# A change to a kernel

A Trainium2 kernel in raw Bass. Each change is traced through the code before it is run; then its result is given, and at the end why.

## The inputs

From the reference program:

~~~python
kernel_name = 'mk_gnn_preln_d4_gnn_r32_f25be0'
~~~

The reference program's inputs, by name, type and shape:

~~~text
x: float32 [50000, 64]
src: int32 [50000]
dst: int32 [50000]
edge_attr_64: float32 [50000, 64]
L0_gnn_W_self0: float32 [64, 64]
L0_gnn_W_neigh0: float32 [64, 64]
L0_gnn_b0: float32 [64]
L0_gnn_W_self1: float32 [64, 64]
L0_gnn_W_neigh1: float32 [64, 64]
L0_gnn_b1: float32 [64]
L1_gnn_l1_wq: float32 [64, 128]
L1_gnn_l1_bq: float32 [128]
L1_gnn_l1_wk: float32 [64, 128]
L1_gnn_l1_bk: float32 [128]
L1_gnn_l1_wv: float32 [64, 128]
L1_gnn_l1_bv: float32 [128]
L1_gnn_l1_ws: float32 [64, 64]
L1_gnn_l1_bs: float32 [64]
L1_gnn_l2_wq: float32 [64, 128]
L1_gnn_l2_bq: float32 [128]
L1_gnn_l2_wk: float32 [64, 128]
L1_gnn_l2_bk: float32 [128]
L1_gnn_l2_wv: float32 [64, 128]
L1_gnn_l2_bv: float32 [128]
L1_gnn_l2_ws: float32 [64, 64]
L1_gnn_l2_bs: float32 [64]
L2_gnn_W1: float32 [128, 64]
L2_gnn_b1: float32 [128]
L2_gnn_W2: float32 [128, 128]
L2_gnn_b2: float32 [128]
L2_gnn_W3: float32 [64, 128]
L2_gnn_b3: float32 [64]
L3_gnn_W_m1: float32 [192, 64]
L3_gnn_b_m1: float32 [64]
L3_gnn_W_m2: float32 [64, 64]
L3_gnn_b_m2: float32 [64]
L3_gnn_W_u1: float32 [64, 64]
L3_gnn_b_u1: float32 [64]
L3_gnn_W_u2: float32 [64, 64]
L3_gnn_b_u2: float32 [64]
L3_gnn_ln_gamma: float32 [64]
L3_gnn_ln_beta: float32 [64]
~~~

## The kernel

This version passes the check below. Parts that the changes do not touch are left out, as marked.

~~~python
import concourse.bass as bass
from concourse import mybir
from contextlib import ExitStack
N = 50000
E = 50000
D = 64
DH = 128
NT = 100
W = 128
T = N // NT
G = 5
GROUPS = T // G
HI, LO = 20, 25
HB = 8
CH = 125
EPAD = 391 * W + W
# ... lines 17 to 23 stand in the diff
ALU = mybir.AluOpType
ACT = mybir.ActivationFunctionType
AX = mybir.AxisListType.X
LN = "red cen sq var ln rstd nrm "
CONV = ("oh he tr_h ht tr_o oht mm_g gt exp_g prod dot tr_a fwd seg sub exp tr_p wm agg den rec state_in state tr ct mm ")
PASS_STAGES = {
    0: LN,
    1: "oh agg deg max rec ev state tr ct mm out",
    2: "oh agg ev state tr ct mm xadd " + LN,
    3: CONV + "out",
    4: CONV + "xadd rsc " + LN,
# ... lines 35 to 42 stand in the diff
         7: "idx hs x", 8: "idx hs ea x"}
STORES = {0: "a", 1: "a", 2: "a b", 3: "a", 4: "a b", 5: "a", 6: "a", 7: "a b c", 8: "b"}
EDGE_PASSES = range(1, 9)
def rank(table, p, name):
    return sum(name in table[q].split() for q in range(p))
def start(p, name):
    return 2 + (GROUPS + 2 * (name == "oh")) * rank(PASS_STAGES, p, name)
# ... lines 50 to 63 left out
def build(nc, a, out):
    ctx = ExitStack()
    with ctx:
# ... lines 67 to 126 left out
        u1b = sb("u1b", [64, 1])
# ... lines 128 to 132 left out
        oh = sb("oh", [128, 2, G, NT])
# ... lines 134 to 154 left out
        z1, z2 = (sb(f"z{k}", [128, 2, G * D]) for k in (1, 2))
        sg = sb("sg", [128, 2, G, 65])
        uz, ue = (sb(f"u{k}", [64, 2, G * NT]) for k in "ze")
# ... lines 158 to 161 left out
        xrow = sb("xrow", [2 * G, W], I32)
        xrf = sb("xrf", [2 * G, W])
# ... lines 164 to 189 left out
        P = ctx.enter_context(nc.psum_tensor("psum_all", [128, 8 * 512], F32))
        def pb(k, cols=512, off=0):
            return P[:, k * 512 + off:k * 512 + off + cols]
# ... lines 193 to 196 left out
        S = {n: sem(f"st_{n}") for n in NAMES}
# ... lines 198 to 206 left out
        s_ea = sem("edge_features_padded")
# ... lines 208 to 224 left out
        baton = {p: sem(f"baton{p}") for p in EDGE_PASSES}
        SELF = {1: Ht[0], 2: Ht[1], 3: Ht[2], 4: Ht[3], 5: Ht[4], 6: Ht[5], 7: Ht[6], 8: Ht[7]}
        TABLE = dict(SELF)
        TABLE[8] = Ht[8]
        XIN = {0: a["x"], 2: a["x"], 4: X1, 7: X2, 8: X3}
# ... lines 230 to 244 stand in the diff
            with eng.If(xmaxc > W):
                if prepare is not None:
                    prepare()
                    hold(eng)
# ... lines 249 to 254 left out
        def at(eng, xb, k):
            return eng.snap(xb, min_val=1, max_val=1 << 30) + k
        block = ctx.enter_context(nc.Block())
        @block.sync
        def _(sp):
# ... lines 260 to 290 left out
            sp.dma_start(u1b[:, :], a["L3_gnn_b_u1"].rearrange("(n o) -> n o", o=1)).then_inc(s_load, 16)
# ... lines 292 to 312 left out
            sp.dma_start(eapad[0:E, :].rearrange("(p t) f -> p (t f)", p=80),
                         a["edge_attr_64"].rearrange("(p t) f -> p (t f)", p=80)).then_inc(s_ea, 16)
# ... lines 315 to 326 left out
            for p in range(NPASS):
# ... lines 328 to 331 left out
                if p == 8:
                    sp.wait_ge(s_ea, 16)
                names = LOADS[p].split()
                with sp.Fori(0, GROUPS // 2) as i:
# ... lines 336 to 342 left out
                    for par in range(2):
# ... lines 344 to 358 left out
                        if "ea" in names:
                            sp.wait_ge(S["tr_e"], before(p, "tr_e", g, par))
# ... lines 361 to 364 left out
                        if "x" in names:
                            reader = "cen" if p == 0 else "xadd"
                            sp.wait_ge(S[reader], before(p, reader, g, par))
                            sp.dma_start(xres[:, par, :, :], tiles_of(XIN[p])[:, tile0, :]).then_inc(L["x"][par], 16)
                    if p:
                        for par in range(2):
                            def body(j):
                                sp.wait_ge(baton[p], at(sp, xb, 0))
                                hold(sp)
                                loads = 0
                                for u in range(G):
# ... lines 376 to 381 left out
                                    if p in (3, 4):
                                        for h in range(2):
                                            sp.dma_start(xrow[h * G + u:h * G + u + 1, :],
# ... lines 385 to 388 left out
                                        sp.dma_start(xea[:, u, :], eapad[bass.ds(s1, W), :]).then_inc(x_in, 16)
                                        loads += 1
                                sp.reg_add(xin, xin, 16 * loads)
                                sp.wait_ge(x_in, sp.snap(xin, min_val=1, max_val=1 << 30))
# ... lines 393 to 400 stand in the diff
            def const(ins):
                nonlocal k
                k += 1
# ... lines 404 to 413 left out
            const(nc.gpsimd.affine_select(out=ident[:, :], in_=ident[:, :], compare_op=ALU.not_equal, fill=1.0, base=0,
# ... lines 415 to 427 left out
            const(nc.gpsimd.memset(xflag[:, :, :], -BIG))
            const(nc.gpsimd.memset(flagw[:, :, :, :], -BIG))
# ... lines 430 to 448 left out
            for p in range(1, NPASS):
# ... lines 450 to 454 left out
                with pool.Fori(0, GROUPS // 2) as i:
# ... lines 456 to 465 left out
                    for par in range(2):
                        def body(j):
                            pool.wait_ge(baton[p], at(pool, xb, 1))
# ... lines 469 to 478 left out
        def _(pe):
# ... lines 480 to 564 left out
            for p in range(1, NPASS):
                pass_written(pe, p - 1)
                pe.reg_mov(xb, 1)
                with pe.Fori(0, GROUPS // 2) as i:
                    g = i * 2
                    xmaxc = pe.value_load(maxc[0:1, bass.ds(i, 1)], min_val=0, max_val=E)
                    def need(name, par):
                        pe.wait_ge(S[name], done(p, name, g, par))
                    def freed(name, par):
                        pe.wait_ge(S[name], before(p, name, g, par))
# ... lines 575 to 601 left out
                    if p in (1, 2):
# ... lines 603 to 609 left out
                        for par in range(2):
                            need("ct", par)
                            freed("out" if p == 1 else "xadd", par)
                            bias = brow[f"s{p - 1}"][0:1, :, :].rearrange("p u f -> p (u f)")
# ... lines 614 to 619 left out
                    elif p == 5:
# ... lines 621 to 627 left out
                        for par in range(2):
                            need("ct", par)
                            freed("out", par)
                            bias = brow["g1"][0:1, :, :].rearrange("p u f -> p (u f)")
# ... lines 632 to 638 left out
                    elif p == 6:
                        for par in range(2):
# ... lines 641 to 644 left out
                            ins.then_inc(S["tr"], 1)
# ... lines 646 to 649 left out
                        for par in range(2):
# ... lines 651 to 654 left out
                            ins.then_inc(S["mm2"], 1)
                    elif p == 7:
                        for par in range(2):
# ... lines 658 to 662 left out
                            ins.then_inc(S["tr"], 1)
# ... lines 664 to 671 left out
                    elif p in (3, 4):
                        l = p - 3
                        end = "out" if p == 3 else "xadd"
                        for par in range(2):
# ... lines 676 to 680 left out
                            ins.then_inc(S["tr_h"], 1)
                        for par in range(2):
# ... lines 683 to 685 left out
                            turn_onehots(4 * par, oh[:, par, :, :]).then_inc(S["tr_o"], 1)
# ... lines 687 to 705 left out
                        for par in range(2):
                            need("wm", par)
                            q = 4 * par
                            weighted_sums(q, par, oh[:, par, :, :]).then_inc(S["agg"], 1)
                            def prepare():
                                pe.wait_ge(baton[p], at(pe, xb, 1))
                                hold(pe)
                                turn_rows(q, par, flags[:, par, 1, :]).then_inc(baton[p], 1)
                                pe.wait_ge(baton[p], at(pe, xb, 4))
                                hold(pe)
                                pick(q, oh[:, par, :, :]).then_inc(baton[p], 1)
                            def body(j):
                                pe.wait_ge(baton[p], at(pe, xb, 8))
                                hold(pe)
                                turn_onehots(q, xoh).then_inc(baton[p], 1)
                                pe.wait_ge(baton[p], at(pe, xb, 10))
                                hold(pe)
                                node_to_edge(q, par).then_inc(baton[p], 1)
                                pe.wait_ge(baton[p], at(pe, xb, 13))
                                hold(pe)
                                turn(pb(q, W)[0:2 * G, :], al[:, par, :], ident[:, :]).then_inc(baton[p], 1)
                                pe.wait_ge(baton[p], at(pe, xb, 18))
# ... lines 728 to 730 left out
                                pe.wait_ge(baton[p], at(pe, xb, 20))
# ... lines 732 to 735 left out
                                pe.wait_ge(baton[p], at(pe, xb, 24))
# ... lines 737 to 739 left out
                        for par in range(2):
                            need("state", par)
                            for u in range(G):
                                ins = turn(pb(4 * par, NT, u * NT), c128[:, par, u, :], ident[0:NT, 0:NT])
                            ins.then_inc(S["tr"], 1)
                        for par in range(2):
                            need("ct", par)
# ... lines 747 to 752 left out
                    else:
                        for par in range(2):
                            pe.wait_ge(L["hs"][par], loaded(p, "hs", g))
                            freed("pre", par)
                            for u in range(G):
                                ins = turn(pb(4 * par, NT, u * NT)[0:65, :], hs66[:, par, u, 0:65], ident[0:NT, 0:NT])
# ... lines 759 to 765 stand in the diff
                            for u in range(G):
                                ins = mm(pb(4 * par + 1, D, u * D)[0:NT, :], hT[0:65, par, u * NT:(u + 1) * NT],
                                         m1w[:, 1, :], start=True, stop=True)
                            ins.then_inc(S["mm_y"], 1)
                        for par in range(2):
                            pe.wait_ge(L["ea"][par], 5 * loaded(p, "ea", g))
                            need("oht", par)
                            hold(pe)
                            turn_features(4 * par, ea[:, par, :, :]).then_inc(S["tr_e"], 1)
                        for par in range(2):
                            pe.wait_ge(gathered[par], gathered_at(p, g))
                            need("yt", par)
                            need("et", par)
                            messages(4 * par, par, m65[:, par, :, :]).then_inc(S["mm_z"], 1)
                        for par in range(2):
                            q = 4 * par
                            need("silu", par)
                            message_sums(q, par, oh[:, par, :, :]).then_inc(S["agg"], 1)
                            def body(j):
                                pe.wait_ge(baton[p], at(pe, xb, 5))
                                hold(pe)
                                turn_onehots(q, xoh).then_inc(baton[p], 1)
                                pe.wait_ge(baton[p], at(pe, xb, 7))
                                hold(pe)
                                turn_features(q, xea).then_inc(baton[p], 1)
# ... lines 791 to 797 stand in the diff
                        for par in range(2):
                            need("state", par)
                            for u in range(G):
                                ins = turn(pb(4 * par + 2, NT, u * NT)[0:65, :], c65[:, par, u, :], ident[0:NT, 0:NT])
                            ins.then_inc(S["tr"], 1)
                        for par in range(2):
                            need("ct", par)
                            mm(pb(4 * par + 3, G * NT)[0:D, :], mu[:, :], ctb[0:65, par, :], start=True, stop=True)\
                                .then_inc(S["mm"], 1)
                        for par in range(2):
                            need("usilu", par)
# ... lines 809 to 811 left out
                            ins.then_inc(S["mm2"], 1)
        @block.scalar
        def _(act):
            fn = nc.scalar.activation
# ... lines 816 to 821 left out
            for n in ACT_STAGES.split():
# ... lines 823 to 826 left out
            for p in range(NPASS):
# ... lines 828 to 830 left out
                if p == 2:
                    fn(dinv[:, :], deg[:, :], ACT.Ln, bias=epsc[0:NT, 1:2]).then_inc(s_act, 1)
                    act.wait_ge(s_act, 1)
                    fn(dinv[:, :], dinv[:, :], ACT.Exp, scale=-0.5).then_inc(s_act, 1)
                with act.Fori(0, GROUPS // 2) as i:
# ... lines 836 to 838 left out
                    def need(name, par):
                        act.wait_ge(S[name], done(p, name, g, par))
                    def freed(name, par):
                        act.wait_ge(S[name], before(p, name, g, par))
# ... lines 843 to 845 left out
                    if p in (1, 2, 5, 6):
                        bank, rows = {1: (1, 128), 2: (1, 128), 5: (1, D), 6: (2, 128)}[p]
                        for par in range(2):
                            need("tr", par)
                            freed("mm", par)
                            fn(ctb[0:rows, par, :], pb(4 * par + bank, G * NT)[0:rows, :], ACT.Copy).then_inc(S["ct"], 1)
                    if p == 1:
                        for par in range(2):
                            need("mm", par)
                            act.wait_ge(ST["a"][par], stored_before(p, "a", g))
                            fn(w3[:, par, :, :], tiles(pb(4 * par + 2, G * D)[0:NT, :], D), ACT.Relu).then_inc(S["out"], 1)
# ... lines 857 to 860 left out
                    if p == 6:
                        for par in range(2):
                            need("mm", par)
                            freed("mm2", par)
                            fn(h6T[:, par, :], pb(4 * par + 3, G * NT), ACT.Relu, bias=g2b[:, 0:1]).then_inc(S["relu"], 1)
                        for par in range(2):
                            store("a", par, w3[:, par, :, :], "out", OUTA[p])
                    if p == 7:
                        for par in range(2):
                            need("sub", par)
                            fn(w1[:, par, :, :], w1[:, par, :, :], ACT.Exp).then_inc(S["exp"], 1)
                    if p in (3, 4):
                        for par in range(2):
                            need("tr_h", par)
                            fn(hT[:, par, :], pb(4 * par, G * NT)[0:66, :], ACT.Copy).then_inc(S["ht"], 1)
                        for par in range(2):
                            need("tr_o", par)
                            fn(ohT[:, par, :], P[0:NT, (4 * par + 2) * 512:(4 * par + 2) * 512 + G * W], ACT.Copy)\
                                .then_inc(S["oht"], 1)
                        for par in range(2):
                            need("mm_g", par)
                            fn(gS[:, par, :, :], two_banks(4 * par, NT, G * 65), ACT.Copy).then_inc(S["gt"], 1)
                        for par in range(2):
                            need("sub", par)
                            fn(rowm[:, par, 3, :], rowm[:, par, 2, :], ACT.Exp).then_inc(S["exp"], 1)
                        for par in range(2):
                            def body(j):
                                act.wait_ge(baton[p], at(act, xb, 9))
                                fn(ohT[:, par, :], P[0:NT, (4 * par + 2) * 512:(4 * par + 2) * 512 + G * W], ACT.Copy)\
                                    .then_inc(baton[p], 1)
                                act.wait_ge(baton[p], at(act, xb, 17))
                                fn(rowm[:, par, 3, :], rowm[:, par, 2, :], ACT.Exp).then_inc(baton[p], 1)
                                act.wait_ge(baton[p], at(act, xb, 31))
                                fn(xs[:, 3:5, :], xs[:, 3:5, :], ACT.Exp).then_inc(baton[p], 1)
                            further(act, p, xb, xmaxc, body)
                        for par in range(2):
                            need("tr", par)
                            fn(ctb[:, par, :], pb(4 * par, G * NT), ACT.Copy).then_inc(S["ct"], 1)
                        if p == 3:
                            for par in range(2):
                                need("mm", par)
                                act.wait_ge(ST["a"][par], stored_before(p, "a", g))
                                fn(w3[:, par, :, :], tiles(pb(4 * par + 1, G * D)[0:NT, :], D), ACT.Copy)\
                                    .then_inc(S["out"], 1)
                                store("a", par, w3[:, par, :, :], "out", OUTA[p])
                    if p == 8:
                        for par in range(2):
                            need("tr_h", par)
                            fn(hT[0:65, par, :], pb(4 * par, G * NT)[0:65, :], ACT.Copy).then_inc(S["ht"], 1)
                        for par in range(2):
                            need("tr_o", par)
                            fn(ohT[:, par, :], P[0:NT, (4 * par + 2) * 512:(4 * par + 2) * 512 + G * W], ACT.Copy)\
                                .then_inc(S["oht"], 1)
                        for par in range(2):
                            need("mm_y", par)
                            fn(ysb[:, par, :], pb(4 * par + 1, G * D)[0:NT, :], ACT.Copy).then_inc(S["yt"], 1)
                        for par in range(2):
                            need("tr_e", par)
# ... lines 919 to 932 stand in the diff
                                fn(ohT[:, par, :], P[0:NT, (4 * par + 2) * 512:(4 * par + 2) * 512 + G * W], ACT.Copy)\
                                    .then_inc(baton[p], 1)
# ... lines 935 to 959 stand in the diff
                    if p in (0, 2, 4, 7, 8):
                        for par in range(2):
                            need("cen", par)
                            fn(w1[:, par, :, :], w0[:, par, :, :], ACT.Square).then_inc(S["sq"], 1)
                        for par in range(2):
                            need("var", par)
                            fn(small[:, par, 2, 0:G], small[:, par, 1, 0:G], ACT.Ln, bias=epsc[0:NT, 0:1], scale=1.0 / D)\
                                .then_inc(S["ln"], 1)
                        for par in range(2):
                            need("ln", par)
                            fn(small[:, par, 3, 0:G], small[:, par, 2, 0:G], ACT.Exp, scale=-0.5).then_inc(S["rstd"], 1)
                    if p in (0, 2, 4, 7):
                        for par in range(2):
                            store("a", par, w3[:, par, :, :], "nrm", OUTA[p])
                    if p == 7:
                        for par in range(2):
                            need("tr", par)
                            freed("mm", par)
                            fn(ctb[0:D, par, :], pb(4 * par + 1, G * NT)[0:D, :], ACT.Copy).then_inc(S["ct"], 1)
                        for par in range(2):
                            need("mm", par)
                            act.wait_ge(ST["c"][par], stored_before(p, "c", g))
                            fn(wc[:, par, :, :], tiles(pb(4 * par + 2, G * D)[0:NT, :], D), ACT.Copy).then_inc(S["out"], 1)
                            store("c", par, wc[:, par, :, :], "out", OUTC[p])
                    if p == 8:
                        for par in range(2):
                            store("b", par, w3[:, par, :, :], "xadd", OUTB[p])
        @block.vector
        def _(dve):
# ... lines 989 to 1028 left out
            v.tensor_tensor(swrow[0:1, :, :], bvrow[0:1, :, 0, :], bvrow[0:1, :, 1, :], ALU.add).then_inc(s_sw, 1)
            dve.wait_ge(s_sw, 1)
            v.tensor_scalar(swrow[0:1, :, :], swrow[0:1, :, :], 0.5, None, ALU.mult).then_inc(w_dve, 1)
# ... lines 1032 to 1040 left out
            v.tensor_scalar(qk[0:65, :, :, :], pb(6, 260)[0:65, :].rearrange("p (l h f) -> p l h f", l=2, h=2),
                            float(D) ** -0.5, None, ALU.mult).then_inc(w_dve, 1)
            v.tensor_copy(mu[:, :], pb(5, D)[0:65, :]).then_inc(w_dve, 1)
            v.tensor_scalar(vw[:, :, :], vw[:, :, :], 0.5, None, ALU.mult).then_inc(w_dve, 1)
# ... lines 1045 to 1085 left out
            for p in range(NPASS):
# ... lines 1087 to 1096 left out
                with dve.Fori(0, GROUPS // 2) as i:
# ... lines 1098 to 1100 left out
                    def need(name, par):
                        dve.wait_ge(S[name], done(p, name, g, par))
                    def freed(name, par):
                        dve.wait_ge(S[name], before(p, name, g, par))
                    def tile0(par):
                        return bass.ds(g * G + par * G, G)
                    def baton_at(n):
                        dve.wait_ge(baton[p], at(dve, xb, n))
# ... lines 1109 to 1118 left out
                    if p == 1:
                        for par in range(2):
# ... lines 1121 to 1129 left out
                                                       by_node(invdeg, tile0(par), D), ALU.mult), "ev")
# ... lines 1131 to 1136 left out
                            state = tiles(xstate[:, 0:G * 65], 65)
# ... lines 1138 to 1153 left out
                            dve.sem_inc(S["state"], 1)
                        next_onehots()
                    if p in (2, 5, 6, 7):
                        width = DH if p == 6 else D
                        scale = invdeg if p == 2 else dinv
                        for par in range(2):
# ... lines 1160 to 1165 left out
                            v.tensor_tensor(into, sums, by_node(scale, tile0(par), width), ALU.mult).then_inc(S["ev"], 1)
                            need("ev", par)
                            def body(j):
# ... lines 1169 to 1175 left out
                                v.tensor_tensor(into, into, xsum, ALU.add).then_inc(baton[p], 1)
                                baton_at(8)
                            further(dve, p, xb, xmaxc, body)
                            dve.sem_inc(S["state"], 1)
                        next_onehots()
                    if p == 5:
                        for par in range(2):
# ... lines 1183 to 1185 left out
                            v.scalar_tensor_tensor(w3b[:, par, :, :], wide, 0.0, by_node(dinv, tile0(par), DH),
                                                   ALU.max, ALU.mult).then_inc(S["out"], 1)
                    if p == 6:
                        for par in range(2):
                            need("mm2", par)
                            dve.wait_ge(ST["a"][par], stored_before(p, "a", g))
                            v.tensor_tensor(w3[:, par, :, :], tiles(pb(4 * par + 2, G * D)[0:NT, :], D),
                                            by_node(dinv, tile0(par), D), ALU.mult).then_inc(S["out"], 1)
                    if p == 7:
                        for par in range(2):
                            v.tensor_tensor(w1[:, par, :, :], c65[:, par, :, 0:D], bias5("g3"), ALU.add).then_inc(S["pre"], 1)
# ... lines 1197 to 1213 left out
                        for par in range(2):
# ... lines 1215 to 1217 left out
                            v.tensor_tensor(w2[:, par, :, :], w0[:, par, :, :], xres[:, par, :, :], ALU.add)\
                                .then_inc(S["xadd"], 1)
                    if p in (3, 4):
# ... lines 1221 to 1234 left out
                        for par in range(2):
                            need("tr_a", par)
                            dve.wait_ge(L["flag"][par], 2 * loaded(p, "flag", g))
                            v.tensor_tensor_scan(rowm[:, par, 0, :], flags[:, par, 0, :], pb(4 * par, W)[0:2 * G, :], -BIG,
                                                 ALU.add, ALU.max).then_inc(S["fwd"], 1)
                        for par in range(2):
                            need("fwd", par)
                            v.tensor_tensor_scan(rowm[:, par, 1, W - 1::-1], flags[:, par, 1, W - 1::-1],
                                                 rowm[:, par, 0, W - 1::-1], -BIG, ALU.add, ALU.max).then_inc(S["seg"], 1)
                        for par in range(2):
                            need("seg", par)
                            v.tensor_tensor(rowm[:, par, 2, :], pb(4 * par, W)[0:2 * G, :], rowm[:, par, 1, :],
                                            ALU.subtract).then_inc(S["sub"], 1)
                        for par in range(2):
                            need("tr_p", par)
                            v.tensor_tensor(pr[:, par, :, :, :], both(m65[:, par, :, :]),
                                            heads(pb(4 * par + 1, 2 * G), 128, 65), ALU.mult).then_inc(S["wm"], 1)
                        for par in range(2):
# ... lines 1253 to 1256 left out
                            need("agg", par)
                            freed("tr", par)
                            v.tensor_scalar(den2, qn[par][:, :, :, D], 1e-16, None, ALU.add).then_inc(S["den"], 1)
# ... lines 1260 to 1262 left out
                            v.tensor_tensor(cview, qn[par][:, :, :, 0:D], heads(den, NT, D), ALU.mult)\
                                .then_inc(S["state_in"], 1)
                            need("state_in", par)
                            state = xstate[:, :].rearrange("p (h u f) -> p h u f", h=2, f=65)
                            xsum = xt[:, :].rearrange("p (h u f) -> p h u f", h=2, f=65)
                            mx = xs[:, 5, :]
                            def node_maxima(into, n):
                                v.tensor_scalar(xcol[:, 0, :], pb(q, 2 * G, 16), -1.0, None, ALU.is_lt).then_inc(baton[p], 1)
                                baton_at(n + 1)
                                v.tensor_tensor(xcol[:, 1, :], pb(q, 2 * G), xcol[:, 0, :], ALU.mult).then_inc(baton[p], 1)
                                baton_at(n + 3)
                                v.tensor_scalar(xs[:, 1, :], pb(q, 2 * G, 48)[0:NT, :], -FLOOR, FLOOR, ALU.mult, ALU.add)\
                                    .then_inc(baton[p], 1)
                                baton_at(n + 4)
                                v.tensor_tensor(into, xs[:, 1, :], pb(q, 2 * G, 32)[0:NT, :], ALU.add).then_inc(baton[p], 1)
                                baton_at(n + 5)
                            def prepare():
                                v.tensor_copy(state, qn[par]).then_inc(baton[p], 1)
                                baton_at(2)
                                node_maxima(mx, 2)
                            def body(j):
# ... lines 1284 to 1294 stand in the diff
                                    .then_inc(baton[p], 1)
                                baton_at(12)
                                v.reduce_sum(al[:, par, :].rearrange("p (h u) -> p h u", h=2), pr[:, par, :, :, :], AX)\
                                    .then_inc(baton[p], 1)
                                baton_at(14)
                                v.tensor_tensor_scan(rowm[:, par, 0, :], xflag[:, 0, :], pb(q, W)[0:2 * G, :], -BIG,
                                                     ALU.add, ALU.max).then_inc(baton[p], 1)
                                baton_at(15)
                                v.tensor_tensor_scan(rowm[:, par, 1, W - 1::-1], xflag[:, 1, W - 1::-1],
                                                     rowm[:, par, 0, W - 1::-1], -BIG, ALU.add, ALU.max)\
                                    .then_inc(baton[p], 1)
                                baton_at(16)
                                v.tensor_tensor(rowm[:, par, 2, :], pb(q, W)[0:2 * G, :], rowm[:, par, 1, :],
                                                ALU.subtract).then_inc(baton[p], 1)
                                baton_at(19)
                                v.tensor_tensor(pr[:, par, :, :, :], both(xm65[:, :, :]), heads(pb(q + 1, 2 * G), 128, 65),
                                                ALU.mult).then_inc(baton[p], 1)
# ... lines 1312 to 1316 left out
                                v.tensor_tensor(xs[:, 3, :], mx, xs[:, 2, :], ALU.subtract).then_inc(baton[p], 1)
                                v.tensor_tensor(xs[:, 4, :], xs[:, 0, :], xs[:, 2, :], ALU.subtract).then_inc(baton[p], 1)
# ... lines 1319 to 1321 left out
                                v.tensor_tensor(state, state, heads(xs[:, 3, :], NT, 65), ALU.mult).then_inc(baton[p], 1)
                                v.tensor_tensor(xsum, xsum, heads(xs[:, 4, :], NT, 65), ALU.mult).then_inc(baton[p], 1)
                                baton_at(35)
                                v.tensor_tensor(state, state, xsum, ALU.add).then_inc(baton[p], 1)
                                baton_at(36)
                                v.tensor_scalar(den2, state[:, :, :, D], 1e-16, None, ALU.add).then_inc(baton[p], 1)
# ... lines 1328 to 1330 left out
                                v.tensor_tensor(cview, state[:, :, :, 0:D], heads(den, NT, D), ALU.mult)\
# ... lines 1332 to 1334 left out
                            dve.sem_inc(S["state"], 1)
                        next_onehots()
                        if p == 4:
                            for par in range(2):
# ... lines 1339 to 1341 left out
                                v.tensor_tensor(w2[:, par, :, :], tiles(pb(4 * par + 1, G * D)[0:NT, :], D),
                                                xres[:, par, :, :], ALU.add).then_inc(S["xadd"], 1)
                    if p == 2:
                        for par in range(2):
                            need("mm", par)
                            dve.wait_ge(L["x"][par], loaded(p, "x", g))
                            dve.wait_ge(ST["b"][par], stored_before(p, "b", g))
                            v.tensor_tensor(w2[:, par, :, :], tiles(pb(4 * par + 2, G * D)[0:NT, :], D),
# ... lines 1350 to 1357 stand in the diff
                                            ALU.mult).then_inc(S["silu"], 1)
                        for par in range(2):
                            q = 4 * par
                            sums = tiles(pb(q, G * 65)[0:NT, :], 65)
                            need("agg", par)
                            freed("tr", par)
                            v.tensor_copy(c65[:, par, :, :], sums).then_inc(S["ev"], 1)
                            need("ev", par)
# ... lines 1366 to 1388 stand in the diff
                            v.tensor_tensor(usT[0:D, par, :], uz[:, par, :], ue[:, par, :], ALU.mult).then_inc(S["usilu"], 1)
                        for par in range(2):
                            need("mm2", par)
                            v.tensor_tensor(w2[:, par, :, :], tiles(pb(4 * par, G * D)[0:NT, :], D),
                                            hs66[:, par, :, 0:D], ALU.add).then_inc(S["pre"], 1)
                    if p in (0, 2, 4, 7, 8):
                        rows = xres if p == 0 else w2
                        for par in range(2):
                            if p == 0:
                                dve.wait_ge(L["x"][par], loaded(p, "x", g))
                            else:
                                need("pre" if p == 8 else "xadd", par)
                            v.reduce_sum(small[:, par, 0, 0:G], rows[:, par, :, :], AX).then_inc(S["red"], 1)
                        for par in range(2):
                            need("red", par)
                            v.scalar_tensor_tensor(w0[:, par, :, :], small5(par, 0, D), -1.0 / D, rows[:, par, :, :],
                                                   ALU.mult, ALU.add).then_inc(S["cen"], 1)
                        for par in range(2):
                            need("sq", par)
                            v.reduce_sum(small[:, par, 1, 0:G], w1[:, par, :, :], AX).then_inc(S["var"], 1)
                        if p == 4:
                            for par in range(2):
                                need("rstd", par)
                                v.tensor_tensor(small[:, par, 3, 0:G], small[:, par, 3, 0:G], dinv[:, tile0(par)],
                                                ALU.mult).then_inc(S["rsc"], 1)
                        for par in range(2):
                            need("rsc" if p == 4 else "rstd", par)
                            if p == 8:
                                v.tensor_tensor(w0[:, par, :, :], w0[:, par, :, :], small5(par, 3, D), ALU.mult)\
                                    .then_inc(S["nrm"], 1)
                            else:
                                dve.wait_ge(ST["a"][par], stored_before(p, "a", g))
                                v.scalar_tensor_tensor(w3[:, par, :, :], w0[:, par, :, :], 0.0, small5(par, 3, D),
                                                       ALU.max, ALU.mult).then_inc(S["nrm"], 1)
                    if p == 8:
                        for par in range(2):
                            need("nrm", par)
                            v.tensor_tensor(w1[:, par, :, :], w0[:, par, :, :], bias5("gamma"), ALU.mult).then_inc(S["gam"], 1)
                        for par in range(2):
                            need("gam", par)
                            v.tensor_tensor(w0[:, par, :, :], w1[:, par, :, :], bias5("beta"), ALU.add).then_inc(S["bet"], 1)
                        for par in range(2):
                            need("bet", par)
                            dve.wait_ge(L["x"][par], loaded(p, "x", g))
                            dve.wait_ge(ST["b"][par], stored_before(p, "b", g))
                            v.tensor_tensor(w3[:, par, :, :], w0[:, par, :, :], xres[:, par, :, :], ALU.add)\
                                .then_inc(S["xadd"], 1)
# ... lines 1436 to 1444 stand in the diff
N_WEIGHT_LOADS = 46
def kernel(**inputs):
    import numpy as _np
    import concourse.bacc as _bacc
# ... lines 1449 to 1460 left out
~~~

## The check

Each version is built for the chip and then run in the instruction-level simulator with its race detector on. The run must end, and the outputs must be finite and agree with the reference within bounds. A version can fail by a data race, a semaphore race, a deadlock, NaN or inf, wrong values, a read of memory that it has not written, or a refusal by the build. The simulator fills memory that was never written with NaN and refuses most reads of bytes that still belong to an earlier tile. The race detector takes semaphore waits and drains, with what follows from them, as order. Queue order serves between TensorE's matmuls and transposes, except in the row-tile case below; on another engine it does not order a compute instruction's write after an earlier compute instruction's read, whatever the distance. It also counts as data races, when nothing orders them, two engines on one PSUM bank and 32-partition quadrant, reads included; two matmuls from different row tiles of one tiling mode into one bank and quadrant; and two Pool instructions in which different Q7 cores both read or both write the same 16 partitions, the cores being counted from each operand's start partition. A wait on an engine's compute instruction covers its earlier compute instructions. Most reads of SBUF or PSUM bytes last written under another tensor's name are refused, padding included.

## Change 1, to the kernel above

~~~diff
--- before.py
+++ after.py
@@ -17,7 +17,6 @@
 PADDST = 1 << 20
 BIG = 1.0e30
 FLOOR = -1.0e29
-ZMIN = -80.0
 F32 = mybir.dt.float32
 BF16 = mybir.dt.bfloat16
 I32 = mybir.dt.int32
@@ -35,8 +34,8 @@
     5: "oh agg ev state tr ct mm out",
     6: "oh agg ev state tr ct mm relu mm2 out",
     7: "oh agg ev state pre max sub exp den rec prob xadd tr ct mm out " + LN,
-    8: "oh tr_h ht tr_o oht mm_y yt tr_e et mm_z clip e1 e2 e3 silu agg ev state tr ct mm "
-       "uclip u1 u2 u3 usilu mm2 pre gam bet xadd " + LN,
+    8: "oh tr_h ht tr_o oht mm_y yt tr_e et mm_z abs e1 e2 lsig e3 silu agg ev state tr ct mm "
+       "ub uabs u1 u2 ulsig u3 usilu mm2 pre gam bet xadd " + LN,
 }
 NAMES = sorted({n for v in PASS_STAGES.values() for n in v.split()})
 LOADS = {0: "x", 1: "idx hs", 2: "idx hs x", 3: "idx hs flag", 4: "idx hs flag x", 5: "idx hs", 6: "idx hs",
@@ -230,15 +229,13 @@
         OUTA = {p: Ht[p] for p in range(8)}
         OUTB = {2: X1, 4: X2, 7: X3, 8: out}
         OUTC = {7: Ht[8]}
-        if NPASS < 9:
-            OUTA[NPASS - 1] = out
         def pass_written(eng, p):
             for n in STORES[p].split():
                 for par in range(2):
                     eng.wait_ge(ST[n][par], 16 + ended(STORES, p, n, 16))
         def hold(eng):
             eng.sem_inc(held, 1)
-        XSTEPS = {1: (1, 11), 2: (0, 8), 3: (7, 39), 4: (7, 39), 5: (0, 8), 6: (0, 8), 7: (0, 8), 8: (0, 17)}
+        XSTEPS = {1: (1, 11), 2: (0, 8), 3: (7, 39), 4: (7, 39), 5: (0, 8), 6: (0, 8), 7: (0, 8), 8: (0, 18)}
         def further(eng, p, xb, xmaxc, body, prepare=None):
             first, each = XSTEPS[p]
             hold(eng)
@@ -393,8 +390,6 @@
                                 sp.sem_inc(baton[p], 1)
                             further(sp, p, xb, xmaxc, body)
             pass_written(sp, NPASS - 1)
-            if NPASS < 9:
-                sp.wait_ge(s_ea, 16)
         @block.gpsimd
         def _(pool):
             k = 0
@@ -759,7 +754,7 @@
                             ins.then_inc(S["tr_h"], 1)
                         for par in range(2):
                             need("oh", par)
-                            freed("uclip", par)
+                            freed("ub", par)
                             turn_onehots(4 * par, oh[:, par, :, :]).then_inc(S["tr_o"], 1)
                         for par in range(2):
                             need("ht", par)
@@ -791,7 +786,7 @@
                                 pe.wait_ge(baton[p], at(pe, xb, 9))
                                 hold(pe)
                                 messages(q, par, xm65).then_inc(baton[p], 1)
-                                pe.wait_ge(baton[p], at(pe, xb, 15))
+                                pe.wait_ge(baton[p], at(pe, xb, 16))
                                 hold(pe)
                                 message_sums(q, par, xoh).then_inc(baton[p], 1)
                             further(pe, p, xb, xmaxc, body)
@@ -919,14 +914,17 @@
                             fn(eT[:, par, :], P[0:D, (4 * par + 2) * 512:(4 * par + 2) * 512 + G * W], ACT.Copy)\
                                 .then_inc(S["et"], 1)
                         for par in range(2):
-                            need("clip", par)
+                            need("mm_z", par)
+                            fn(z1[:, par, :], pb(4 * par + 1, G * D), ACT.Abs).then_inc(S["abs"], 1)
+                        for par in range(2):
+                            need("abs", par)
                             fn(z1[:, par, :], z1[:, par, :], ACT.Exp, scale=-1.0).then_inc(S["e1"], 1)
                         for par in range(2):
                             need("e1", par)
                             fn(z2[:, par, :], z1[:, par, :], ACT.Ln, bias=epsc[:, 1:2]).then_inc(S["e2"], 1)
                         for par in range(2):
-                            need("e2", par)
-                            fn(z1[:, par, :], z2[:, par, :], ACT.Exp, scale=-1.0).then_inc(S["e3"], 1)
+                            need("lsig", par)
+                            fn(z1[:, par, :], z2[:, par, :], ACT.Exp).then_inc(S["e3"], 1)
                         for par in range(2):
                             def body(j):
                                 act.wait_ge(baton[p], at(act, xb, 6))
@@ -935,25 +933,31 @@
                                 act.wait_ge(baton[p], at(act, xb, 8))
                                 fn(eT[:, par, :], P[0:D, (4 * par + 2) * 512:(4 * par + 2) * 512 + G * W], ACT.Copy)\
                                     .then_inc(baton[p], 1)
+                                act.wait_ge(baton[p], at(act, xb, 10))
+                                fn(z1[:, par, :], pb(4 * par + 1, G * D), ACT.Abs).then_inc(baton[p], 1)
                                 act.wait_ge(baton[p], at(act, xb, 11))
                                 fn(z1[:, par, :], z1[:, par, :], ACT.Exp, scale=-1.0).then_inc(baton[p], 1)
                                 act.wait_ge(baton[p], at(act, xb, 12))
                                 fn(z2[:, par, :], z1[:, par, :], ACT.Ln, bias=epsc[:, 1:2]).then_inc(baton[p], 1)
-                                act.wait_ge(baton[p], at(act, xb, 13))
-                                fn(z1[:, par, :], z2[:, par, :], ACT.Exp, scale=-1.0).then_inc(baton[p], 1)
+                                act.wait_ge(baton[p], at(act, xb, 14))
+                                fn(z1[:, par, :], z2[:, par, :], ACT.Exp).then_inc(baton[p], 1)
                             further(act, p, xb, xmaxc, body)
                         for par in range(2):
                             need("tr", par)
                             fn(ctb[0:65, par, :], pb(4 * par + 2, G * NT)[0:65, :], ACT.Copy).then_inc(S["ct"], 1)
                         for par in range(2):
-                            need("uclip", par)
-                            fn(ue[:, par, :], uz[:, par, :], ACT.Exp, scale=-1.0).then_inc(S["u1"], 1)
+                            need("mm", par)
+                            fn(ue[:, par, :], pb(4 * par + 3, G * NT)[0:D, :], ACT.Abs, bias=u1b[:, 0:1])\
+                                .then_inc(S["uabs"], 1)
+                        for par in range(2):
+                            need("uabs", par)
+                            fn(ue[:, par, :], ue[:, par, :], ACT.Exp, scale=-1.0).then_inc(S["u1"], 1)
                         for par in range(2):
                             need("u1", par)
                             fn(ue[:, par, :], ue[:, par, :], ACT.Ln, bias=epsc[0:D, 1:2]).then_inc(S["u2"], 1)
                         for par in range(2):
-                            need("u2", par)
-                            fn(ue[:, par, :], ue[:, par, :], ACT.Exp, scale=-1.0).then_inc(S["u3"], 1)
+                            need("ulsig", par)
+                            fn(ue[:, par, :], ue[:, par, :], ACT.Exp).then_inc(S["u3"], 1)
                     if p in (2, 4, 7):
                         for par in range(2):
                             store("b", par, w2[:, par, :, :], "xadd", OUTB[p])
@@ -1284,11 +1288,11 @@
                                 baton_at(2)
                                 xonehots(par, 2)
                                 baton_at(5)
-                                v.tensor_copy(xrf[:, :], xrow[:, :]).then_inc(baton[p], 1)
+                                v.tensor_scalar(xrf[:, :], xrow[:, :], -BIG, None, ALU.mult).then_inc(baton[p], 1)
                                 baton_at(6)
                                 for s in range(2):
                                     v.tensor_tensor(xflag[:, s, 1 - s:W - s], xrf[:, 1:W], xrf[:, 0:W - 1],
-                                                    ALU.not_equal).then_inc(baton[p], 1)
+                                                    ALU.subtract).then_inc(baton[p], 1)
                                     baton_at(7 + s)
                                 baton_at(11)
                                 v.tensor_tensor(pr[:, par, :, :, :], q2[par], both(xm65[:, :, :]), ALU.mult)\
@@ -1350,8 +1354,9 @@
                                             xres[:, par, :, :], ALU.add).then_inc(S["xadd"], 1)
                     if p == 8:
                         for par in range(2):
-                            need("mm_z", par)
-                            v.tensor_scalar(z1[:, par, :], pb(4 * par + 1, G * D), ZMIN, None, ALU.max).then_inc(S["clip"], 1)
+                            need("e2", par)
+                            v.scalar_tensor_tensor(z2[:, par, :], pb(4 * par + 1, G * D), 0.0, z2[:, par, :],
+                                                   ALU.min, ALU.subtract).then_inc(S["lsig"], 1)
                         for par in range(2):
                             need("e3", par)
                             v.tensor_tensor(sg[:, par, :, 0:D], tiles(pb(4 * par + 1, G * D), D), tiles(z1[:, par, :], D),
@@ -1366,23 +1371,28 @@
                             def body(j):
                                 baton_at(2)
                                 xonehots(par, 2)
-                                baton_at(10)
-                                v.tensor_scalar(z1[:, par, :], pb(q + 1, G * D), ZMIN, None, ALU.max)\
-                                    .then_inc(baton[p], 1)
-                                baton_at(14)
+                                baton_at(13)
+                                v.scalar_tensor_tensor(z2[:, par, :], pb(q + 1, G * D), 0.0, z2[:, par, :],
+                                                       ALU.min, ALU.subtract).then_inc(baton[p], 1)
+                                baton_at(15)
                                 v.tensor_tensor(sg[:, par, :, 0:D], tiles(pb(q + 1, G * D), D), tiles(z1[:, par, :], D),
                                                 ALU.mult).then_inc(baton[p], 1)
-                                baton_at(16)
+                                baton_at(17)
                                 v.tensor_tensor(c65[:, par, :, :], c65[:, par, :, :], sums, ALU.add)\
                                     .then_inc(baton[p], 1)
-                                baton_at(17)
+                                baton_at(18)
                             further(dve, p, xb, xmaxc, body)
                             dve.sem_inc(S["state"], 1)
                         next_onehots()
                         for par in range(2):
                             need("mm", par)
-                            v.tensor_scalar(uz[:, par, :], pb(4 * par + 3, G * NT)[0:D, :], u1b[:, 0:1], ZMIN,
-                                            ALU.add, ALU.max).then_inc(S["uclip"], 1)
+                            u = pb(4 * par + 3, G * NT)[0:D, :]
+                            v.tensor_scalar(uz[:, par, :], u, u1b[:, 0:1], None, ALU.add).then_inc(S["ub"], 1)
+                        for par in range(2):
+                            need("u2", par)
+                            need("ub", par)
+                            v.scalar_tensor_tensor(ue[:, par, :], uz[:, par, :], 0.0, ue[:, par, :],
+                                                   ALU.min, ALU.subtract).then_inc(S["ulsig"], 1)
                         for par in range(2):
                             need("u3", par)
                             freed("mm2", par)
@@ -1436,9 +1446,9 @@
                     hold(dve)
 NPASS = 9
 PE_STAGES = "tr mm mm2 agg tr_h tr_o mm_g exp_g tr_a tr_p mm_y tr_e mm_z"
-ACT_STAGES = "ct out relu exp ht oht gt yt et e1 e2 e3 u1 u2 u3 sq ln rstd"
+ACT_STAGES = "ct out relu exp ht oht gt yt et abs uabs e1 e2 e3 u1 u2 u3 sq ln rstd"
 DVE_STAGES = ("oh he ev state state_in deg max rec den xadd prod dot fwd seg sub wm pre prob rsc red cen var nrm gam bet "
-              "clip silu uclip usilu")
+              "lsig silu ub ulsig usilu")
 POOL_CONSTS = 22
 CNT_DONE, SCOL_DONE, FLAG_DONE, WSF_DONE = 25, 28, 32, 37
 W_DVE = 11
~~~

### Trace

1. The hunks, in order.
- The `ZMIN` constant goes.
- The pass 8 stage names change: `clip` becomes `abs`, `lsig` is added, and `uclip` becomes `ub uabs` plus `ulsig`.
- The `NPASS < 9` branches go, in two places.
- `XSTEPS[8]` goes from 17 to 18.
- PE waits `freed("ub")` in place of `freed("uclip")`, and its overflow wait moves from 15 to 16.
- ACT gains `Abs` reads of bank `4*par+1` into `z1` and of bank `4*par+3` into `ue`. The last `Exp` now waits for `lsig`/`ulsig`.
- The overflow flags of passes 3 and 4 become differences of `-BIG * xrow`.
- DVE replaces the clips with `scalar_tensor_tensor` on `z2` and `ue`, and with a bias add into `uz`.
- The engine stage lists are updated.

2. Do removed names leave a reader? `ZMIN` was used in three DVE clips, and all three are replaced. `NPASS = 9` makes `if NPASS < 9` false both times, so removing those branches takes no live wait away. `S` is built from `NAMES`, which comes from `PASS_STAGES`, so `abs`, `lsig`, `ub`, `uabs` and `ulsig` get semaphores. The stage lists put `abs uabs` with ACT and `lsig ub ulsig` with DVE, which matches the engines that issue them.

3. Is the pass 8 overflow count consistent? After the loads the baton stands at 1, and Pool takes it to 2. `xonehots(par, 2)` is left out, but PE waits for 5 next, as before. The rest runs as follows:
- PE 5→6, ACT 6→7, PE 7→8, ACT 8→9, PE messages 9→10.
- ACT Abs 10→11, Exp 11→12, Ln 12→13.
- DVE `baton_at(13)`→14, ACT Exp 14→15, DVE product 15→16.
- PE sums 16→17, DVE add 17→18.
`baton_at(18)` closes the trip, and `XSTEPS[8] = (0, 18)` agrees. For a second trip the base moves by 18, so no engine waits for a value that never comes. The chain is serial, so Abs and the DVE read of bank `q+1` do not overlap.

4. Is the main message chain ordered on `z1`, `z2` and bank `4*par+1`? ACT waits `need("mm_z", par)` and reads the bank. Then come `e1` and `e2`. DVE waits `need("e2", par)` before it reads the same bank and rewrites `z2`. ACT's last Exp waits `lsig`, and `silu` waits `e3`. Every pair on bank 1 or bank 5 has a semaphore chain.
For the next trip, PE waited `silu` before `agg`, and the next `mm_z` comes later on PE. Abs waits for that `mm_z`, so it cannot overwrite `z1` while the old `silu` reads it. The same chain covers `z2`, since `silu` follows `e3`, which follows `lsig`.

5. Is the arithmetic right? The argument is min(z,0) − ln(1+exp(−|z|)), which is log sigmoid. Its Exp is at most 1, and the inner Ln argument lies in (1, 2], given that `epsc[:, 1:2]` holds one, as its earlier use implies. No overflow follows. The update stage computes |u+b| by `ACT.Abs` with `bias=u1b[:, 0:1]`, and `uz` holds u+b, so it agrees. `u1b` is [64, 1] and the operand has D = 64 partitions. Each new DVE instruction has at most one PSUM tensor input.

6. Do the new flags in passes 3 and 4 overflow? The largest printed pad value is `PADDST = 1 << 20`, which times 1e30 is about 1.05e36, under the fp32 limit. Equal neighbours give exactly 0. Ascending different neighbours give a difference near −1e30 or below. Added to a scan state of −1e30 it stays finite. The edge columns keep the `-BIG` memset. The count of `then_inc` is unchanged at one copy plus two flags. Whether the rows ascend is in lines that are left out.

7. Does `freed("ub", par)` protect bank `4*par+3`? `turn_onehots` writes 640 columns from bank `4*par+2`, so it reaches bank `4*par+3`. The last readers there are now `ub` on DVE and `uabs` on ACT, and PE waits only for `ub`. But PE's previous `mm2` waited `need("usilu", par)`. `usilu` waits `u3`, `u3` waits `ulsig`, `ulsig` waits `u2`, `u2` waits `u1`, and `u1` waits `uabs`. The ACT read is therefore over before the bank is written again.

8. Are the two reads of that bank ordered with each other? ACT has:
`need("mm", par)` then `fn(ue[:, par, :], pb(4 * par + 3, G * NT)[0:D, :], ACT.Abs, ...)`.
DVE has:
`need("mm", par)` then `v.tensor_scalar(uz[:, par, :], u, u1b[:, 0:1], ...)` with `u = pb(4 * par + 3, G * NT)[0:D, :]`.
On the first trip with par 0, both wait for the same `mm` increment and both read bank 3, columns 0 to 499, partitions 0 to 63. That is quadrants 0 and 1 for both. With par 1 it is bank 7.
Does something earlier or later separate them? ACT's preceding work is the `ct` copies, which precede `mm`. DVE's is `next_onehots()`, after which it waits only for `mm`. ACT does not wait for `ub` before Abs. DVE waits for `u2` only in the second loop, after both `ub` instructions. No chain runs from the end of `uabs` to the start of `ub`, nor the other way.
The Trainium skill's PSUM page says that ScalarE and VectorE on one bank and quadrant at once raise a collision, a read with a read included, and that colliding reads mostly return wrong data. The check counts this as a race. It recurs at a middle trip and at the last, since the waits have the same form.

9. Did the removed code have this pair? There only DVE read bank `4*par+3` in `uclip`, and ACT read `uz` from SBUF after it. The second PSUM reader is new here.

10. Are the `uz` and `ue` rewrites safe? `ub` of the next trip follows `mm`, which on PE follows the earlier `mm2`, which waited `usilu`, so the old reads are done. `ulsig` waits both `u2` and `ub`, and thereby orders the DVE write of `uz` before its read on the same engine.

11. Weighing. The baton count, the message chain, the flags and the reuse of bank `4*par+3` close on printed waits. The unordered pair `uabs`/`ub` does not, and it holds in every trip of pass 8, with both engines released by one increment. No deadlock, NaN or build refusal shows in the printed lines. The forecast is a data race, a PSUM bank conflict between ACT and DVE on banks 3 and 7.

Verdict before the run: it fails with a data race (chance of passing: 4 in 100).

### Result

The version failed with a data race.

~~~text
PsumBankConflict: PSUM bank conflict (core 0): Activation READ(psum_all) and the earlier DVE READ(psum_all) both use PSUM bank 3, partitions 0-31, and nothing orders them: the earlier instruction is DVE instruction #6477 and engine Activation is only synchronized with DVE instructions through #6474.
Prior Instruction I-10209 : DVE TensorScalarPtr wait:S[st_mm]>=R[DVE_tmp_10044] out=[dt.float32@uz_set:[[1000, 64], [1, 500]]] in=[dt.float32@psum_all_set+1536:[[4096, 64], [1, 500]], dt.float32@u1b_set:[[1, 64], [1, 1]]] op0=AluOpType.add reverse0=False op1=AluOpType.bypass reverse1=False apply_transpose=False is_tensor_scalar_addr=False is_scalar_tensor_tensor=False is_tensor_tensor_scan=False negate_second_output=False  update:S[st_ub]++1
Current Instruction I-7498 : ACT Activation wait:S[st_mm]>=R[Activation_tmp_7488] out=[dt.float32@ue_set:[[1000, 64], [1, 500]]] in=[dt.float32@psum_all_set+1536:[[4096, 64], [1, 500]], dt.float32@u1b_set:[[1, 64], [1, 1]], 1, 0] func=ActivationFunctionType.Abs  update:S[st_uabs]++1
~~~

## Trying a fix

Step 8 already found this. I-10209 is DVE's `ub` and I-7498 is ACT's `uabs`; both wait on `st_mm` and read `psum_all_set+1536`, bank 3. A repair must leave one reader or order both; taking Abs from `uz` after `ub` leaves only DVE.

~~~diff
--- before.py
+++ after.py
@@ -947,7 +947,6 @@
                             fn(ctb[0:65, par, :], pb(4 * par + 2, G * NT)[0:65, :], ACT.Copy).then_inc(S["ct"], 1)
                         for par in range(2):
-                            need("mm", par)
-                            fn(ue[:, par, :], pb(4 * par + 3, G * NT)[0:D, :], ACT.Abs, bias=u1b[:, 0:1])\
-                                .then_inc(S["uabs"], 1)
+                            need("ub", par)
+                            fn(ue[:, par, :], uz[:, par, :], ACT.Abs).then_inc(S["uabs"], 1)
                         for par in range(2):
                             need("uabs", par)
~~~

ACT now waits for `ub` and reads SBUF, so banks 3 and 7 have only the DVE reader there, and `freed("ub", par)` covers it directly. `uz` already includes the bias, so the value is unchanged. `ub` waits only for `mm`, so no cycle arises. The next `ub` follows `usilu`, hence `uabs`, which keeps the new wait and the rewrite of `uz` ordered. The remaining risk is a fault the first one hid, perhaps in the flags. Chance of passing: 88 in 100.

The patched version passed the check.

The pass confirms that taking Abs from `uz` after `ub` cures the fault and that the check finds no second one; the patched version was not run on a chip. It gives up Abs straight from PSUM with its fused bias, and with that its independence from `ub`; the rest of the change stays. The flags, named as a risk, brought no failure.

## Why change 1 failed

The rule that decides is that two engines on one PSUM bank and quadrant need an order, reads included; it stands in the check and on the Trainium skill's PSUM page. Before the change DVE alone read this result, in `uclip`, and ACT took `uz` from SBUF after it. That page measured overlapping ScalarE and VectorE reads as an error with mostly wrong data, so a chip would be harmed where the two reads overlap.

The trace in hindsight. The forecast of a data race was right. Step 8 decided it: the bank, columns and partitions that it gives match the printed access patterns. Step 9 correctly showed that the second reader of the `mm` result was new. Its words that only DVE read bank `4*par+3` are too wide: ACT's `oht` and `et` copies read the first 128 columns of that bank, and `ct` and `mm` order them before `ub`. Step 3 leaned on the left-out `xonehots` for counts 2 to 5, step 6 left the row order open, and step 8 passed over the left-out body of `next_onehots()`; the message settles that nothing there orders this pair. Step 11 therefore said too much when it let the baton count and the flags close on printed waits. The pass of the patched version, which leaves the baton counts and the flags alone, supports steps 3 and 6 in the simulator, as far as the inputs enter the overflow branches, which the printed lines do not show. The conflict on bank 7 for the second `par` follows from the same lines but is not named by the message.

To carry over. When a change adds an access to PSUM, look for accesses by another engine to the same bank and 32-partition quadrant, reads and other columns included, and check that a wait or a drain, or what follows from them, orders the two. A shared wait on the matmul that produced it orders neither reader against the other.
